# Graph-attention layer with residual norm: honouring the 1e-8 term of the cosine denominator through a data-dependent slow path

A Trainium2 kernel in raw Bass, reviewed for correctness before it was run.

## The reference

~~~python
import numpy as np
import jax
import jax.numpy as jnp
def _softmax(x, axis=-1):
    return jax.nn.softmax(x, axis=axis)
def _gelu(x):
    return jax.nn.gelu(x, approximate=True)
def _silu(x):
    return jax.nn.silu(x)
def _sigmoid(x):
    return jax.nn.sigmoid(x)
def _layernorm(x, axis=-1, eps=1e-05):
    m = jnp.mean(x, axis=axis, keepdims=True)
    v = jnp.var(x, axis=axis, keepdims=True)
    return (x - m) / jnp.sqrt(v + eps)
def _scatter_add(tgt, idx, src, axis=0):
    return tgt.at[idx].add(src)
def _segment_sum(src, seg, n):
    return jax.ops.segment_sum(src, seg, n)
kernel_name = 'mk_adj_resnorm_d1_adj_r2_0559c7'
def setup_inputs(seed: int=0):
    np.random.seed(seed)
    _w = jnp.asarray
    def _rec_inputs():
        import jax
        import jax.numpy as jnp
        _gk = jax.random.key(seed)
        x = -0.0002928 + 1 * jax.random.normal(jax.random.fold_in(_gk, 1), (8192, 256), jnp.float32)
        _w = (1.0 + jnp.arange(8192, dtype=jnp.float32)) ** (-0.5)
        _w = _w / _w.mean()
        _pij = jnp.clip(0.000488281 * _w[:, None] * _w[None, :], 0.0, 1.0)
        _a = jax.random.uniform(jax.random.fold_in(_gk, 2), (8192, 8192)) < _pij
        adj = _a.astype(jnp.int32)
        return (x, adj)
    x, adj = _rec_inputs()
    def _L0_gnn_setup():
        import jax, jax.numpy as jnp
        import numpy as np
        EPS = 1e-08
        key = jax.random.key(seed)
        k1, k2, k3 = jax.random.split(key, 3)
        N, IN_DIM, OUT_DIM = (4096, 256, 256)
        h = jax.random.normal(k1, (N, IN_DIM), dtype=jnp.float32)
        adj = jax.random.randint(k2, (N, N), 0, 2, dtype=jnp.int32)
        W = jax.random.normal(k3, (OUT_DIM, IN_DIM), dtype=jnp.float32) * (1.0 / np.sqrt(IN_DIM))
        return {'h': h, 'adj': adj, 'W': W}
    _L0_gnn_all = _L0_gnn_setup()
    _L0_gnn_in = {k: v for k, v in _L0_gnn_all.items() if k in ('W',)}
    del _L0_gnn_all
    return {'x': x, 'adj': adj, 'L0_gnn_W': _L0_gnn_in['W']}
def reference(x, adj, L0_gnn_W):
    import jax
    import jax.numpy as jnp
    def _L0_gnn_ref(h, adj, W):
        import jax, jax.numpy as jnp
        import numpy as np
        EPS = 1e-08
        Wh = h @ W.T
        N = Wh.shape[0]
        norms = jnp.linalg.norm(Wh, axis=1, keepdims=True)
        sim = Wh @ Wh.T / (norms * norms.T + EPS)
        mask = (adj > 0) | jnp.eye(N, dtype=bool)
        sim_masked = jnp.where(mask, sim, -jnp.inf)
        alpha = jax.nn.softmax(sim_masked, axis=1)
        return alpha @ Wh
    x = _layernorm(x + _L0_gnn_ref(x, adj, L0_gnn_W), axis=-1)
    return x
_drawn_inputs = setup_inputs
def setup_inputs(seed=0):
    import zlib
    import numpy as np
    out = dict(_drawn_inputs(seed))
    spreads = {}
    factors = {}
    for name, (base, spread) in spreads.items():
        noise = np.random.default_rng([zlib.crc32(name.encode()), seed]).standard_normal(out[name].shape)
        drawn = base * np.exp(spread * noise) if base else spread * noise
        out[name] = jnp.asarray(drawn.astype(out[name].dtype))
    for name, factor in factors.items():
        out[name] = (out[name] * factor).astype(out[name].dtype)
    return out
~~~

## The kernel before

This version passed the check below.

~~~python
from contextlib import ExitStack
import numpy as np
import concourse.bass as bass
from concourse import mybir
F32 = mybir.dt.float32
F32R = mybir.dt.float32r
BF16 = mybir.dt.bfloat16
I32 = mybir.dt.int32
U32 = mybir.dt.uint32
ALU = mybir.AluOpType
ACT = mybir.ActivationFunctionType
AX = mybir.AxisListType
P = 128
N = 8192
D = 256
KD = D // P
NT = N // P
NQ = 8
QC = N // NQ
QB = QC // P
BITS = 16
G = P // BITS
RND = 8
PAIRS = 8
TW = D + 2
ONE, RN = D, D + 1
P0 = 8
XR = 4
RING = 8
EPS_LN = 1e-5
TINY = 1e-36
MASKED = -3e38
C_ID, C_BLK, C_PACK, C_LANE = 0, P, P + NT, P + NT + G
C_HALF, C_TINY, C_EPS, C_F = C_LANE + 1, C_LANE + 2, C_LANE + 3, C_LANE + 4
I_BIT, I_DIAG, I_N = 0, BITS, BITS + G
def build(nc, xT, x, adj, wT, cf, ci, out):
    table = nc.dram_tensor("table", (N, TW), F32).ap()
    ctx = ExitStack()
    with ctx:
        def sb(name, shape, dt):
            return ctx.enter_context(nc.sbuf_tensor(name, shape, dt))
        def sem(name):
            return ctx.enter_context(nc.semaphore(name))
        whT = sb("whT", [P, KD, N], F32)
        adj_sb = sb("adj_sb", [P, 2 * NQ - 1, QC], I32)
        mask = sb("mask", [P, NQ, QC], BF16)
        bias = sb("bias", [P, 2, N], BF16)
        gat = sb("gat", [P, PAIRS, 2, TW], F32)
        gT = sb("gT", [P, 2, KD, 2, P], F32)
        prob = sb("prob", [P, 2, 2, P], F32)
        own = sb("own", [P, G], I32)
        keys = sb("keys", [P, G, NT], F32)
        base = sb("base", [P, NT], F32)
        used = sb("used", [P, NT], F32)
        small = sb("small", [P, 3], F32)
        most = sb("most", [1, 2], I32)
        topb = sb("topb", [P, RND], F32)
        topk = sb("topk", [P, G, RND], F32)
        topi = sb("topi", [P, G, RND], I32)
        bits = sb("bits", [P, RND, G, BITS], I32)
        rows = sb("rows", [P, 2, NT], U32)
        rows_now = sb("rows_now", [P, PAIRS, 2], U32)
        xyz = sb("xyz", [P, 4, D], F32)
        stats = sb("stats", [P, 6], F32)
        mv = sb("mv", [P, 2, 2], F32)
        rstd = sb("rstd", [P, 2, 2], F32)
        cf_sb = sb("cf_sb", [P, C_F], F32)
        ci_sb = sb("ci_sb", [P, I_N], I32)
        idb = sb("idb", [P, P], BF16)
        idr = sb("idr", [P, P], F32R)
        packw = sb("packw", [P, G], BF16)
        zeros = sb("zeros", [P, P], BF16)
        wT_sb = mask[:, :, :].rearrange("p q c -> p (q c)").bitcast(F32)[:, 0:KD * D].rearrange("p (k o) -> p k o", k=KD)
        den, count = small[:, 0:2], small[:, 2:3]
        ident = cf_sb[:, C_ID:C_ID + P]
        x_ring = xyz[:, :, :].rearrange("p r (k n) -> p r k n", k=KD)
        unit = prob[:, :, :, :].rearrange("p a b c -> p a (b c)")
        tab = bias[:, 1, :].bitcast(F32)[:, 0:RING * TW].rearrange("p (r w) -> p r w", r=RING)
        junk = gT[:, 0, 0, :, :].rearrange("p b c -> p (b c)")
        ssq, ssg = gT[:, 1, 0, 0, 0:P0], gT[:, 1, 0, 0, P0:2 * P0]
        def bank(name):
            return ctx.enter_context(nc.psum_tensor(name, [P, 512], F32))
        words_ps = [bank("words0"), bank("words1")]
        gT_ps = [bank("gT0"), bank("gT1")]
        s_ps = [bank("s0"), bank("s1")]
        o_ps = [bank("o0"), bank("o1")]
        consts_in = sem("consts_in")
        consts_ready = sem("consts_ready")
        x_in = [sem(f"x_in{k}") for k in range(XR // 2)]
        wh_done = sem("wh_done")
        tab_copied = sem("tab_copied")
        ss_ready = sem("ss_ready")
        r_ready = sem("r_ready")
        unit_ready = sem("unit_ready")
        unitT_done = sem("unitT_done")
        unitT_saved = sem("unitT_saved")
        tab_stored = [sem(f"tab_stored{k}") for k in range(RING // 2)]
        table_ready = sem("table_ready")
        adj_in = [[sem(f"adj_in{a}{q}") for q in range(NQ)] for a in range(2)]
        conv_done = sem("conv_done")
        packed = sem("packed")
        count_ready = sem("count_ready")
        words_read = sem("words_read")
        countT_done = sem("countT_done")
        sel_done = sem("sel_done")
        g_ready = [sem(f"g_ready{k}") for k in range(PAIRS)]
        g_free = [sem(f"g_free{k}") for k in range(PAIRS)]
        gT_done = sem("gT_done")
        gT_saved = sem("gT_saved")
        s_done = sem("s_done")
        prob_ready = sem("prob_ready")
        tile_done = sem("tile_done")
        res_in = [sem("res_in0"), sem("res_in1")]
        y_read = sem("y_read")
        var_ready = sem("var_ready")
        rstd_ready = sem("rstd_ready")
        z_ready = sem("z_ready")
        stored = [sem("stored0"), sem("stored1")]
        dve_step = sem("dve_step")
        pool_step = sem("pool_step")
        def pairs_of(eng, a, tile_no):
            selected = eng.snap(tile_no)
            eng.wait_ge(consts_in, 48)
            eng.wait_ge(sel_done, selected)
            top = eng.value_load(most[0:1, a:a + 1], min_val=1, max_val=NT)
            eng.reg_add(tile_no, tile_no, 1)
            return eng.snap((top + 1) >> 1)
        def wait(eng, s, value):
            if not isinstance(value, int) or value > 0:
                eng.wait_ge(s, value)
        def tiles(eng, body):
            for t in range(3):
                body(t, t % 2)
            with eng.Fori(0, (NT - 6) // 2) as i:
                body(2 * i + 3, 1)
                body(2 * i + 4, 0)
            for t in range(NT - 3, NT):
                body(t, t % 2)
        def buffer(a, b):
            return (b + a * PAIRS // 2) % PAIRS
        def pass_of(r):
            return nc.s_assert_within(r, 0, NT // (2 * PAIRS) - 1, skip_runtime_bounds_check_because="a lane has 64 columns")
        def ring(t):
            return xyz[:, t % 4, :] if isinstance(t, int) else xyz[:, bass.ds(t & 3, 1), :].rearrange("p r d -> p (r d)")
        def adj_part(a, q):
            return adj_sb[:, 2 * NQ - 2 if q == NQ - 1 else a * (NQ - 1) + q, :]
        def half(t):
            return t // 2 if isinstance(t, int) else (t >> 1)
        block = ctx.enter_context(nc.Block())
        @block.sync
        def _(sp):
            sp.dma_start(cf_sb[:, :], cf).then_inc(consts_in, 16)
            sp.dma_start(ci_sb[:, :], ci).then_inc(consts_in, 16)
            sp.dma_start(wT_sb[:, :, :], wT.rearrange("(k p) o -> p k o", p=P)).then_inc(consts_in, 16)
            def load_adj(t, a, q):
                used = NQ * t + q + 1 - (NQ if q == NQ - 1 else 2 * NQ)
                before = 16 * (half(t) + (1 if q >= 2 else a))
                if not isinstance(t, int):
                    used, before = sp.snap(used), sp.snap(before)
                    sp.wait_ge(consts_in, 48)
                wait(sp, conv_done, used)
                if not isinstance(t, int) or t >= 2:
                    sp.wait_ge(adj_in[a if q >= 2 else 1 - a][(q - 2) % NQ], before)
                sp.dma_start(adj_part(a, q), adj[bass.ds(t * P, P), q * QC:(q + 1) * QC]).then_inc(adj_in[a][q], 16)
            def project(i, load):
                for k in range(0, P0, 2):
                    m = P0 * i + k
                    wait(sp, wh_done, m - 2)
                    sp.dma_start(x_ring[:, k % XR:k % XR + 2, :, :].rearrange("p a k n -> p a (k n)"),
                                 xT[m:m + 2, :, :, :].rearrange("a p k n -> p a (k n)")).then_inc(x_in[k % XR // 2], 16)
                    if m >= 4:
                        store(m - 4)
                    if k % 4 == 2 and m < NT - 2:
                        load(k // 4)
            def store(m):
                sp.wait_ge(r_ready, m + 2)
                k = m % RING
                sp.dma_start(table[m * P:(m + 2) * P, :].rearrange("(a p) w -> p a w", p=P), tab[:, k:k + 2, :]).then_inc(tab_stored[k // 2], 16)
            for i in range(P0):
                project(i, lambda h: load_adj(i // 4, i // 4, i % 4 * 2 + h))
            for m in (NT - 4, NT - 2):
                store(m)
            for k in range(RING // 2):
                sp.wait_ge(tab_stored[k], 16 * NT // RING)
            sp.sem_inc(table_ready, 1)
            place = sp.alloc_register("place")
            def load_res(t, a):
                gone = 16 * half(t - 2)
                if isinstance(t, int):
                    to = ring(t)
                else:
                    sp.reg_mov(place, t & 3)
                    at = nc.s_assert_within(sp.snap(place), 0, 3, skip_runtime_bounds_check_because="two bits")
                    to = xyz[:, bass.ds(at, 1), :].rearrange("p r d -> p (r d)")
                wait(sp, y_read, t - 1)
                if not isinstance(t, int) or t >= 4:
                    sp.wait_ge(stored[a], gone)
                sp.dma_start(to, x[bass.ds(t * P, P), :]).then_inc(res_in[a], 16)
            def store_out(t, a):
                sp.wait_ge(z_ready, t + 1)
                sp.dma_start(out[bass.ds(t * P, P), :], ring(t)).then_inc(stored[a], 16)
            load_adj(1, 1, NQ - 1)
            for t in range(2, 8):
                for q in range(NQ):
                    load_adj(t, t % 2, q)
                if t >= 4:
                    load_res(t - 4, t % 2)
            with sp.Fori(4, NT // 2) as i:
                for a in range(2):
                    store_out(2 * i + a - 8, a)
                    for q in range(NQ):
                        load_adj(2 * i + a, a, q)
                    load_res(2 * i + a - 4, a)
            for t in range(NT, NT + 8):
                store_out(t - 8, t % 2)
                if t < NT + 4:
                    load_res(t - 4, t % 2)
            for a in range(2):
                sp.wait_ge(stored[a], 16 * NT // 2)
        @block.gpsimd
        def _(pool):
            pool.memset(gat[:, :, :, :], 0.0).then_inc(consts_ready, 1)
            pool.memset(tab[:, :, ONE:ONE + 1], 1.0).then_inc(pool_step, 1)
            pool.memset(zeros[:, :], 0.0).then_inc(consts_ready, 1)
            def project(i):
                for k in range(P0):
                    m = P0 * i + k
                    pool.sem_clear(pool_step)
                    pool.wait_ge(ss_ready, m + 1)
                    pool.tensor_tensor(ssg[:, k:k + 1], ssq[:, k:k + 1], cf_sb[:, C_TINY:C_TINY + 1], ALU.add).then_inc(pool_step, 1)
                    pool.wait_ge(pool_step, 1)
                    pool.tensor_tensor(tab[:, k % RING, RN:RN + 1], ssg[:, k:k + 1], cf_sb[:, C_HALF:C_HALF + 1], ALU.pow).then_inc(r_ready, 1)
            pool.wait_ge(pool_step, 1)
            pool.wait_ge(consts_in, 48)
            project(0)
            with pool.Fori(1, P0) as i:
                project(i)
            pool.wait_ge(table_ready, 1)
            tile_no = pool.alloc_register("tile_no")
            pool.reg_mov(tile_no, 1)
            uses = [pool.alloc_register(f"uses{k}") for k in range(PAIRS)]
            for u in uses:
                pool.reg_mov(u, 1)
            def gather(a, r, b):
                k = buffer(a, b)
                pool.sem_clear(pool_step)
                pool.wait_ge(g_free[k], pool.snap(uses[k]))
                pool.tensor_copy(rows_now[:, k, :], rows[:, a, bass.ds((r * PAIRS + b) * 2, 2)]).then_inc(pool_step, 1)
                pool.wait_ge(pool_step, 1)
                for s in range(2):
                    pool.indirect_dma_start(
                        out=gat[:, k, s, :], out_offset=None, in_=table,
                        in_offset=bass.IndirectOffsetOnAxis(ap=rows_now[:, k, s:s + 1], axis=0),
                        bounds_check=N - 1, oob_is_err=False).then_inc(g_ready[k], 16)
                pool.reg_add(uses[k], uses[k], 1)
            def inverse_dev(t, a):
                pool.sem_clear(pool_step)
                pool.wait_ge(var_ready, t + 1)
                pool.tensor_tensor(rstd[:, a, 0:1], mv[:, a, 1:2], cf_sb[:, C_EPS:C_EPS + 1], ALU.add).then_inc(pool_step, 1)
                pool.wait_ge(pool_step, 1)
                pool.tensor_tensor(rstd[:, a, 1:2], rstd[:, a, 0:1], cf_sb[:, C_HALF:C_HALF + 1], ALU.pow).then_inc(rstd_ready, 1)
            def tile(t, a):
                if not isinstance(t, int) or t >= 3:
                    inverse_dev(t - 3, 1 - a)
                pairs = pairs_of(pool, a, tile_no)
                def step(r, b):
                    with pool.If(r * PAIRS + b < pairs):
                        gather(a, r, b)
                        if b + 1 < PAIRS:
                            step(r, b + 1)
                with pool.Fori(0, (pairs + (PAIRS - 1)) >> 3) as r:
                    r = pass_of(r)
                    gather(a, r, 0)
                    step(r, 1)
            tiles(pool, tile)
            for t in range(NT - 3, NT):
                inverse_dev(t, t % 2)
        @block.vector
        def _(dve):
            step = [0]
            def restart():
                dve.sem_clear(dve_step)
                step[0] = 0
            def then(ins):
                step[0] += 1
                ins.then_inc(dve_step, 1)
                dve.wait_ge(dve_step, step[0])
            dve.wait_ge(consts_in, 48)
            dve.tensor_copy(idb[:, :], ident).then_inc(consts_ready, 1)
            dve.tensor_copy(idr[:, :], ident).then_inc(consts_ready, 1)
            dve.tensor_copy(packw[:, :], cf_sb[:, C_PACK:C_PACK + G]).then_inc(consts_ready, 1)
            def normalise(m, k):
                dve.wait_ge(r_ready, m + 1)
                wait(dve, unitT_done, m - 1)
                dve.tensor_scalar(unit[:, k % 2, :], tab[:, k, 0:D], tab[:, k, RN:RN + 1], None, ALU.mult).then_inc(unit_ready, 1)
            def project(i):
                for k in range(P0):
                    m = P0 * i + k
                    dve.wait_ge(wh_done, m + 1)
                    wait(dve, tab_stored[k // 2], 16 * i)
                    dve.tensor_copy(tab[:, k, 0:D], s_ps[k % 2][:, 0:D]).then_inc(tab_copied, 1)
                    if not isinstance(m, int) or m >= 2:
                        normalise(m - 2, (k - 2) % P0)
            project(0)
            with dve.Fori(1, P0) as i:
                project(i)
            for m in range(NT - 2, NT):
                normalise(m, m % P0)
            def select_round(a, r):
                dve.max(topb[:, :], base[:, :])
                for g in range(G):
                    last = dve.max(topk[:, g, :], keys[:, g, :])
                then(last)
                dve.tensor_scalar(rows[:, a, bass.ds(r * RND, RND)], topb[:, :], -1.0 / 512, cf_sb[:, C_LANE:C_LANE + 1], ALU.mult, ALU.add)
                then(dve.tensor_copy(topi[:, :, :], topk[:, :, :]))
                then(dve.tensor_tensor(bits[:, :, :, :],
                                       topi[:, :, :].rearrange("p g (s o) -> p s g o", o=1).broadcast_to([P, RND, G, BITS]),
                                       ci_sb[:, I_BIT:I_BIT + BITS].rearrange("p (u v k) -> p u v k", u=1, v=1).broadcast_to([P, RND, G, BITS]),
                                       ALU.bitwise_and))
                then(dve.tensor_scalar(bias[:, a, bass.ds(r * RND * P, RND * P)], bits[:, :, :, :].rearrange("p s g k -> p (s g k)"),
                                       0.0, MASKED, ALU.is_equal, ALU.mult))
            def convert(t, a):
                for q in range(NQ):
                    dve.wait_ge(adj_in[a][q], 16 * (half(t) + 1))
                    wait(dve, packed, NQ * t + q + 1 - NQ)
                    dve.tensor_scalar(mask[:, q, :], adj_part(a, q), 0, None, ALU.is_gt).then_inc(conv_done, 1)
            def make_keys(t, a):
                restart()
                dve.wait_ge(packed, NQ * t + NQ)
                by_block = words_ps[a][:, :].rearrange("p (b g) -> p b g", g=G)
                dve.tensor_copy(own[:, :], words_ps[a][:, bass.ds(t * G, G)])
                then(dve.tensor_reduce(used[:, :], by_block, AX.X, ALU.max))
                here = used[:, bass.ds(t, 1)]
                dve.tensor_tensor(own[:, :], own[:, :], ci_sb[:, I_DIAG:I_DIAG + G], ALU.bitwise_or)
                then(dve.tensor_scalar(here, here, 1.0, None, ALU.add))
                then(dve.tensor_scalar(base[:, :], used[:, :], 0.0, None, ALU.is_gt))
                dve.tensor_reduce(count[:, :], base[:, :], AX.X, ALU.add).then_inc(count_ready, 1)
                then(dve.tensor_tensor(base[:, :], base[:, :], cf_sb[:, C_BLK:C_BLK + NT], ALU.mult))
                then(dve.tensor_tensor(keys[:, :, :], words_ps[a][:, :].rearrange("p (b g) -> p g b", g=G),
                                       base[:, :].rearrange("p (o b) -> p o b", o=1).broadcast_to([P, G, NT]), ALU.add))
                dve.sem_inc(words_read, 1)
                then(dve.tensor_scalar(keys[:, :, bass.ds(t, 1)].rearrange("p g o -> p (g o)"), own[:, :], base[:, bass.ds(t, 1)], None, ALU.add))
            def select(t, a):
                restart()
                if isinstance(t, int) and t == 1:
                    dve.wait_ge(table_ready, 1)
                wait(dve, tile_done, t - 1)
                dve.wait_ge(countT_done, t + 1)
                dve.tensor_reduce(most[0:1, a:a + 1], words_ps[a][0:1, 0:P], AX.X, ALU.max).then_inc(dve_step, 1)
                step[0] += 1
                select_round(a, 0)
                top = dve.value_load(most[0:1, a:a + 1], min_val=1, max_val=NT)
                with dve.If(top > RND):
                    with dve.Fori(1, (top + (RND - 1)) >> 3) as r:
                        r = nc.s_assert_within(r, 1, NT // RND - 1, skip_runtime_bounds_check_because="a lane has 64 columns")
                        restart()
                        then(dve.scalar_tensor_tensor(keys[:, :, :], base[:, :].rearrange("p (o b) -> p o b", o=1).broadcast_to([P, G, NT]),
                                                      topb[:, RND - 1:RND], keys[:, :, :], ALU.is_lt, ALU.mult))
                        then(dve.scalar_tensor_tensor(base[:, :], base[:, :], topb[:, RND - 1:RND], base[:, :], ALU.is_lt, ALU.mult))
                        select_round(a, r)
                dve.sem_inc(sel_done, 1)
            def residual(t, a):
                restart()
                dve.wait_ge(tile_done, t + 1)
                dve.wait_ge(res_in[a], 16 * (half(t) + 1))
                then(dve.reciprocal(den[:, a:a + 1], o_ps[a][:, ONE:ONE + 1]))
                then(dve.scalar_tensor_tensor(ring(t), o_ps[a][:, 0:D], den[:, a:a + 1], ring(t), ALU.mult, ALU.add))
                dve.sem_inc(y_read, 1)
                then(dve.bn_stats(stats[:, :], ring(t)))
                dve.bn_aggr(mv[:, a, :], stats[:, :]).then_inc(var_ready, 1)
            def scale_rows(t, a):
                dve.wait_ge(rstd_ready, t + 1)
                wait(dve, stored[a], 16 * half(t))
                dve.tensor_scalar(ring(t), ring(t), mv[:, a, 0:1], rstd[:, a, 1:2], ALU.subtract, ALU.mult).then_inc(z_ready, 1)
            def tile(t, a):
                select(t, a)
                if not isinstance(t, int) or t >= 4:
                    scale_rows(t - 4, a)
                if not isinstance(t, int) or t >= 2:
                    residual(t - 2, a)
                if not isinstance(t, int) or t + 1 < NT:
                    make_keys(t + 1, 1 - a)
                if not isinstance(t, int) or t + 2 < NT:
                    convert(t + 2, a)
            convert(0, 0)
            make_keys(0, 0)
            convert(1, 1)
            for t in range(4):
                tile(t, t % 2)
            with dve.Fori(2, NT // 2 - 1) as i:
                tile(2 * i, 0)
                tile(2 * i + 1, 1)
            for t in range(NT - 2, NT):
                tile(t, t % 2)
            for t in range(NT, NT + 4):
                scale_rows(t - 4, t % 2)
                if t < NT + 2:
                    residual(t - 2, t % 2)
        @block.scalar
        def _(act):
            def save_unitT(m, k):
                act.wait_ge(unitT_done, m + 1)
                act.activation(whT[:, :, bass.ds(m * P, P)], gT_ps[k % 2][:, 0:D].rearrange("p (k n) -> p k n", k=KD), ACT.Copy).then_inc(unitT_saved, 1)
            def project(i):
                for k in range(P0):
                    m = P0 * i + k
                    act.wait_ge(tab_copied, m + 1)
                    wait(act, ss_ready, m)
                    wait(act, r_ready, m - P0 + 1)
                    act.activation(junk, tab[:, k, 0:D], ACT.Square, accum_out=ssq[:, k:k + 1]).then_inc(ss_ready, 1)
                    if not isinstance(m, int) or m >= 3:
                        save_unitT(m - 3, (k - 3) % P0)
            project(0)
            with act.Fori(1, P0) as i:
                project(i)
            for m in range(NT - 3, NT):
                save_unitT(m, m % P0)
            act.wait_ge(r_ready, NT)
            pair = act.alloc_register("pair")
            act.reg_mov(pair, 1)
            tile_no = act.alloc_register("tile_no")
            act.reg_mov(tile_no, 1)
            act.activation(junk[0:1, 0:1], junk[0:1, 0:1], ACT.Copy).then_inc(prob_ready, 1)
            act.wait_ge(prob_ready, 1)
            def save_gT(b):
                act.wait_ge(gT_done, act.snap(pair))
                act.activation(gT[:, b % 2, :, :, :].rearrange("p k s n -> p (k s n)"), gT_ps[b % 2][:, :], ACT.Copy).then_inc(gT_saved, 1)
            def exps(a, b):
                act.wait_ge(s_done, act.snap(pair))
                for s in range(2):
                    last = act.activation(prob[:, b % 2, s, :], s_ps[b % 2][:, s * P:(s + 1) * P], ACT.Exp, scale=gat[:, buffer(a, b), s, RN:RN + 1])
                last.then_inc(prob_ready, 1)
            def tile(t, a):
                pairs = pairs_of(act, a, tile_no)
                def step(r, b):
                    with act.If(r * PAIRS + b < pairs):
                        save_gT(b)
                        exps(a, b - 1)
                        act.reg_add(pair, pair, 1)
                        if b + 1 < PAIRS:
                            step(r, b + 1)
                        else:
                            with act.If(r * PAIRS + PAIRS == pairs):
                                exps(a, b)
                    with act.Else():
                        exps(a, b - 1)
                with act.Fori(0, (pairs + (PAIRS - 1)) >> 3) as r:
                    with act.If(r > 0):
                        save_gT(0)
                        exps(a, PAIRS - 1)
                    with act.Else():
                        save_gT(0)
                    act.reg_add(pair, pair, 1)
                    step(r, 1)
            for t in range(2):
                tile(t, t % 2)
            with act.Fori(1, NT // 2) as i:
                tile(2 * i, 0)
                tile(2 * i + 1, 1)
        @block.tensor
        def _(pe):
            pe.wait_ge(consts_in, 48)
            pe.wait_ge(consts_ready, 5)
            def unitT(m, k):
                pe.wait_ge(unit_ready, m + 1)
                wait(pe, unitT_saved, m - 1)
                for h in range(KD):
                    last = pe.transpose(gT_ps[k % 2][:, h * P:(h + 1) * P], unit[:, k % 2, h * P:(h + 1) * P], ident)
                last.then_inc(unitT_done, 1)
            def project(i):
                for k in range(P0):
                    m = P0 * i + k
                    pe.wait_ge(x_in[k % XR // 2], 16 * (2 * i + k // XR + 1))
                    wait(pe, tab_copied, m - 1)
                    for h in range(KD):
                        last = pe.matmul(s_ps[k % 2][:, 0:D], x_ring[:, k % XR, h, :], wT_sb[:, h, :], start=(h == 0), stop=(h == KD - 1))
                    last.then_inc(wh_done, 1)
                    if not isinstance(m, int) or m >= 3:
                        unitT(m - 3, (k - 3) % P0)
            project(0)
            with pe.Fori(1, P0) as i:
                project(i)
            for m in range(NT - 3, NT):
                unitT(m, m % P0)
            pe.wait_ge(unitT_saved, NT)
            for k in range(PAIRS):
                pe.matmul(o_ps[0][:, k:k + 1], zeros[:, :], zeros[:, 0:1], start=True, stop=True).then_inc(g_free[k], 1)
            pe.matmul(o_ps[0][:, PAIRS:PAIRS + 1], zeros[:, :], zeros[:, 0:1], start=True, stop=True).then_inc(s_done, 1)
            pair = pe.alloc_register("pair")
            landed = [pe.alloc_register(f"landed{k}") for k in range(PAIRS)]
            pe.reg_mov(pair, 0)
            tile_no = pe.alloc_register("tile_no")
            pe.reg_mov(tile_no, 1)
            for u in landed:
                pe.reg_mov(u, 32)
            def transposes(a, b):
                k = buffer(a, b)
                pe.wait_ge(g_ready[k], pe.snap(landed[k]))
                for s in range(2):
                    for h in range(KD):
                        last = pe.transpose(gT_ps[b % 2][:, (2 * h + s) * P:(2 * h + s + 1) * P].bitcast(F32R),
                                            gat[:, k, s, h * P:(h + 1) * P].bitcast(F32R), idr[:, :])
                last.then_inc(gT_done, 1)
                pe.reg_add(landed[k], landed[k], 32)
            def products(t, a, r, b, n):
                pe.wait_ge(gT_saved, n)
                ps = s_ps[b % 2]
                pe.matmul(ps[:, 0:2 * P], idb[:, :], bias[:, a, bass.ds((r * PAIRS + b) * 2 * P, 2 * P)], start=True, stop=False, skip_group_check=True)
                for s in range(2):
                    for h in range(KD):
                        last = pe.matmul(ps[:, s * P:(s + 1) * P], gT[:, b % 2, h, s, :], whT[:, h, bass.ds(t * P, P)],
                                         start=False, stop=(h == KD - 1), skip_group_check=True)
                last.then_inc(s_done, 1)
            def add_up(a, b, n):
                pe.wait_ge(prob_ready, n)
                for s in range(2):
                    last = pe.matmul(o_ps[a][:, 0:D + 1], prob[:, b % 2, s, :], gat[:, buffer(a, b), s, 0:D + 1], start=False, stop=False, skip_group_check=True)
                last.then_inc(g_free[buffer(a, b)], 1)
            def attend(t, a, pairs):
                wait(pe, y_read, t - 1)
                pe.matmul(o_ps[a][:, 0:D + 2], zeros[:, :], zeros[:, 0:1].broadcast_to([P, D + 2]), start=True, stop=False, skip_group_check=True)
                def finish(r, b):
                    more = not isinstance(t, int) or t + 1 < NT
                    held = buffer(1 - a, 0) in (buffer(a, b), buffer(a, b - 1))
                    products(t, a, r, b, pe.snap(pair))
                    if more and not held:
                        transposes(1 - a, 0)
                    if b >= 1:
                        add_up(a, b - 1, pe.snap(pair))
                    else:
                        with pe.If(pairs > 1):
                            add_up(a, PAIRS - 1, pe.snap(pair))
                    add_up(a, b, pe.snap(pair) + 1)
                    if more and held:
                        transposes(1 - a, 0)
                    pe.reg_add(pair, pair, 1)
                def step(r, b):
                    with pe.If(r * PAIRS + b < pairs):
                        products(t, a, r, b - 1, pe.snap(pair))
                        transposes(a, b)
                        if b >= 2:
                            add_up(a, b - 2, pe.snap(pair))
                        else:
                            with pe.If(r > 0):
                                add_up(a, PAIRS - 1, pe.snap(pair))
                        pe.reg_add(pair, pair, 1)
                        if b + 1 < PAIRS:
                            step(r, b + 1)
                        else:
                            with pe.If(r * PAIRS + PAIRS == pairs):
                                finish(r, b)
                    with pe.Else():
                        finish(r, b - 1)
                with pe.Fori(0, (pairs + (PAIRS - 1)) >> 3) as r:
                    r = pass_of(r)
                    with pe.If(r > 0):
                        products(t, a, pass_of(r - 1), PAIRS - 1, pe.snap(pair))
                        transposes(a, 0)
                        add_up(a, PAIRS - 2, pe.snap(pair))
                        pe.reg_add(pair, pair, 1)
                    step(r, 1)
                pe.matmul(o_ps[a][:, D:D + 2], zeros[:, :], zeros[:, 0:2], start=False, stop=True, skip_group_check=True).then_inc(tile_done, 1)
            def pack(t, a):
                for q in range(NQ):
                    pe.wait_ge(conv_done, NQ * t + q + 1)
                    for b in range(QB):
                        at = (q * QB + b) * G
                        last = pe.matmul(words_ps[a][:, at:at + G], mask[:, q, b * P:(b + 1) * P], packw[:, :], start=True, stop=True)
                    last.then_inc(packed, 1)
            def transpose_count(t, a):
                pe.wait_ge(count_ready, t + 1)
                pe.wait_ge(words_read, t + 1)
                pe.matmul(words_ps[a][0:1, 0:P], count[:, :], ident, start=True, stop=True).then_inc(countT_done, 1)
            def tile(t, a):
                if not isinstance(t, int) or t + 1 < NT:
                    transpose_count(t + 1, 1 - a)
                pairs = pairs_of(pe, a, tile_no)
                if not isinstance(t, int) or t + 2 < NT:
                    pack(t + 2, a)
                attend(t, a, pairs)
            pack(0, 0)
            transpose_count(0, 0)
            pack(1, 1)
            transposes(0, 0)
            pe.reg_add(pair, pair, 1)
            tiles(pe, tile)
def kernel(x, adj, L0_gnn_W):
    from concourse import bacc
    from concourse.bass_utils import run_bass_kernel_spmd
    cf = np.zeros((P, C_F), np.float32)
    lane = np.arange(P)
    cf[:, C_ID:C_ID + P] = np.eye(P)
    cf[:, C_BLK:C_BLK + NT] = (NT - np.arange(NT)) * 65536.0
    cf[lane, C_PACK + lane // BITS] = 2.0 ** (lane % BITS)
    cf[:, C_LANE] = N + lane
    cf[:, C_HALF], cf[:, C_TINY], cf[:, C_EPS] = -0.5, TINY, EPS_LN
    ci = np.zeros((P, I_N), np.int32)
    ci[:, I_BIT:I_BIT + BITS] = 1 << np.arange(BITS)
    ci[lane, I_DIAG + lane // BITS] = 1 << (lane % BITS)
    x, adj, w = np.asarray(x), np.asarray(adj), np.asarray(L0_gnn_W)
    arrays = {
        "xT": np.ascontiguousarray(x.reshape(NT, P, KD, P).transpose(0, 3, 2, 1)),
        "x": np.ascontiguousarray(x),
        "adj": np.ascontiguousarray(adj),
        "wT": np.ascontiguousarray(w.T),
        "cf": cf,
        "ci": ci,
    }
    nc = bacc.Bacc("TRN2", target_bir_lowering=False, num_devices=1)
    args = [nc.dram_tensor(n, a.shape, mybir.dt.from_np(a.dtype), kind="ExternalInput").ap() for n, a in arrays.items()]
    out = nc.dram_tensor("out", (N, D), F32, kind="ExternalOutput").ap()
    build(nc, *args, out)
    return run_bass_kernel_spmd(nc, [arrays], core_ids=[0]).results[0]["out"]
~~~

## The change

The earlier kernel divides by the product of norms and drops the reference's EPS of 1e-8. This version reduces the inverse row norms to one maximum during setup. If any exceeds `FAR`, a `slow` flag makes VectorE rescale each pair of score blocks by 1/(1 + EPS·r_i·r_j) before ScalarE takes the exponential. With ordinary norms the flag is 0, `corrected` is pre-loaded with `PLENTY`, and the main pipeline keeps its old schedule.

~~~diff
--- before.py
+++ after.py
@@ -28,14 +28,19 @@
 XR = 4
 RING = 8
 EPS_LN = 1e-5
 TINY = 1e-36
-MASKED = -3e38
+EPS_SIM = 1e-8
+FAR = 2.0
+FLOOR = -3e20
+PLENTY = NT * (N // P // 2) + 1
+MASKED = -1e30
 C_ID, C_BLK, C_PACK, C_LANE = 0, P, P + NT, P + NT + G
 C_HALF, C_TINY, C_EPS, C_F = C_LANE + 1, C_LANE + 2, C_LANE + 3, C_LANE + 4
 I_BIT, I_DIAG, I_N = 0, BITS, BITS + G
 def build(nc, xT, x, adj, wT, cf, ci, out):
     table = nc.dram_tensor("table", (N, TW), F32).ap()
+    inverse = nc.dram_tensor("inverse", (1, N), F32).ap()
     ctx = ExitStack()
     with ctx:
         def sb(name, shape, dt):
             return ctx.enter_context(nc.sbuf_tensor(name, shape, dt))
@@ -52,9 +57,9 @@
         keys = sb("keys", [P, G, NT], F32)
         base = sb("base", [P, NT], F32)
         used = sb("used", [P, NT], F32)
         small = sb("small", [P, 3], F32)
-        most = sb("most", [1, 2], I32)
+        most = sb("most", [1, 3], I32)
         topb = sb("topb", [P, RND], F32)
         topk = sb("topk", [P, G, RND], F32)
         topi = sb("topi", [P, G, RND], I32)
         bits = sb("bits", [P, RND, G, BITS], I32)
@@ -75,8 +80,10 @@
         ident = cf_sb[:, C_ID:C_ID + P]
         x_ring = xyz[:, :, :].rearrange("p r (k n) -> p r k n", k=KD)
         unit = prob[:, :, :, :].rearrange("p a b c -> p a (b c)")
         tab = bias[:, 1, :].bitcast(F32)[:, 0:RING * TW].rearrange("p (r w) -> p r w", r=RING)
+        r_row = bits[:, 0:1, :, :].rearrange("p s g k -> p (s g k)").bitcast(F32)
+        factor = bits[:, 1:2, :, :].rearrange("p s g k -> p (s g k)").bitcast(F32)
         junk = gT[:, 0, 0, :, :].rearrange("p b c -> p (b c)")
         ssq, ssg = gT[:, 1, 0, 0, 0:P0], gT[:, 1, 0, 0, P0:2 * P0]
         def bank(name):
             return ctx.enter_context(nc.psum_tensor(name, [P, 512], F32))
@@ -109,8 +116,14 @@
         gT_saved = sem("gT_saved")
         s_done = sem("s_done")
         prob_ready = sem("prob_ready")
         tile_done = sem("tile_done")
+        far_ready = sem("far_ready")
+        inverse_in = sem("inverse_in")
+        farT_done = sem("farT_done")
+        mode_ready = sem("mode_ready")
+        row_in = sem("row_in")
+        corrected = sem("corrected")
         res_in = [sem("res_in0"), sem("res_in1")]
         y_read = sem("y_read")
         var_ready = sem("var_ready")
         rstd_ready = sem("rstd_ready")
@@ -258,12 +271,22 @@
                 pool.wait_ge(var_ready, t + 1)
                 pool.tensor_tensor(rstd[:, a, 0:1], mv[:, a, 1:2], cf_sb[:, C_EPS:C_EPS + 1], ALU.add).then_inc(pool_step, 1)
                 pool.wait_ge(pool_step, 1)
                 pool.tensor_tensor(rstd[:, a, 1:2], rstd[:, a, 0:1], cf_sb[:, C_HALF:C_HALF + 1], ALU.pow).then_inc(rstd_ready, 1)
+            pool.wait_ge(mode_ready, 1)
+            slow = pool.value_load(most[0:1, 2:3], min_val=0, max_val=1)
+            with pool.If(slow > 0):
+                pool.dma_start(inverse[0:1, :].rearrange("o (n w) -> (o n) w", w=1), table[:, RN:RN + 1], allow_slow_non_contiguous=True).then_inc(inverse_in, 16)
+                pool.wait_ge(inverse_in, 16)
+            def load_row(t):
+                pool.dma_start(r_row, inverse[0:1, bass.ds(t * P, P)].broadcast_to([P, P])).then_inc(row_in, 16)
             def tile(t, a):
                 if not isinstance(t, int) or t >= 3:
                     inverse_dev(t - 3, 1 - a)
                 pairs = pairs_of(pool, a, tile_no)
+                if not isinstance(t, int) or t >= 1:
+                    with pool.If(slow > 0):
+                        load_row(t - 1)
                 def step(r, b):
                     with pool.If(r * PAIRS + b < pairs):
                         gather(a, r, b)
                         if b + 1 < PAIRS:
@@ -272,8 +295,11 @@
                     r = pass_of(r)
                     gather(a, r, 0)
                     step(r, 1)
             tiles(pool, tile)
+            with pool.If(slow > 0):
+                pool.wait_ge(sel_done, NT + 1)
+                load_row(NT - 1)
             for t in range(NT - 3, NT):
                 inverse_dev(t, t % 2)
         @block.vector
         def _(dve):
@@ -292,8 +318,9 @@
             def normalise(m, k):
                 dve.wait_ge(r_ready, m + 1)
                 wait(dve, unitT_done, m - 1)
                 dve.tensor_scalar(unit[:, k % 2, :], tab[:, k, 0:D], tab[:, k, RN:RN + 1], None, ALU.mult).then_inc(unit_ready, 1)
+                dve.tensor_copy(base[:, bass.ds(m, 1)], tab[:, k, RN:RN + 1])
             def project(i):
                 for k in range(P0):
                     m = P0 * i + k
                     dve.wait_ge(wh_done, m + 1)
@@ -371,19 +398,59 @@
             def scale_rows(t, a):
                 dve.wait_ge(rstd_ready, t + 1)
                 wait(dve, stored[a], 16 * half(t))
                 dve.tensor_scalar(ring(t), ring(t), mv[:, a, 0:1], rstd[:, a, 1:2], ALU.subtract, ALU.mult).then_inc(z_ready, 1)
+            seen = dve.alloc_register("seen")
+            dve.reg_mov(seen, 2)
+            def correct(t, a):
+                with dve.If(slow > 0):
+                    restart()
+                    dve.wait_ge(row_in, 16 * (t + 1))
+                    top = dve.value_load(most[0:1, a:a + 1], min_val=1, max_val=NT)
+                    pairs = dve.snap((top + 1) >> 1)
+                    def one(j, b):
+                        k = (j + a * (PAIRS // 2)) & (PAIRS - 1)
+                        restart()
+                        dve.wait_ge(s_done, dve.snap(seen))
+                        for s in range(2):
+                            r_j = gat[:, bass.ds(k, 1), s, RN:RN + 1].rearrange("p o w -> p (o w)")
+                            ps = s_ps[b][:, s * P:(s + 1) * P]
+                            then(dve.tensor_scalar(factor, r_row, r_j, None, ALU.mult))
+                            then(dve.tensor_scalar(factor, factor, EPS_SIM, 1.0, ALU.mult, ALU.add))
+                            then(dve.reciprocal(factor, factor))
+                            then(dve.tensor_tensor(factor, ps, factor, ALU.mult))
+                            then(dve.tensor_scalar(ps, factor, FLOOR, None, ALU.max))
+                        dve.sem_inc(corrected, 1)
+                        dve.reg_add(seen, seen, 1)
+                    with dve.Fori(0, (pairs + 1) >> 1) as r:
+                        r = nc.s_assert_within(r, 0, NT // 4 - 1, skip_runtime_bounds_check_because="a lane has 64 columns")
+                        one(2 * r, 0)
+                        with dve.If(2 * r + 1 < pairs):
+                            one(2 * r + 1, 1)
             def tile(t, a):
                 select(t, a)
+                if not isinstance(t, int) or t >= 1:
+                    correct(t - 1, 1 - a)
                 if not isinstance(t, int) or t >= 4:
                     scale_rows(t - 4, a)
                 if not isinstance(t, int) or t >= 2:
                     residual(t - 2, a)
                 if not isinstance(t, int) or t + 1 < NT:
                     make_keys(t + 1, 1 - a)
                 if not isinstance(t, int) or t + 2 < NT:
                     convert(t + 2, a)
+            restart()
+            then(dve.tensor_reduce(count[:, :], base[:, :], AX.X, ALU.max))
+            dve.sem_inc(far_ready, 1)
             convert(0, 0)
+            dve.wait_ge(farT_done, 1)
+            then(dve.tensor_reduce(den[0:1, 0:1], o_ps[0][0:1, 0:P], AX.X, ALU.max))
+            then(dve.tensor_scalar(most[0:1, 2:3], den[0:1, 0:1], FAR, None, ALU.is_gt))
+            slow = dve.value_load(most[0:1, 2:3], min_val=0, max_val=1)
+            dve.sem_inc(mode_ready, 1)
+            dve.sem_inc(corrected, 1)
+            with dve.If(slow == 0):
+                dve.sem_inc(corrected, PLENTY)
             make_keys(0, 0)
             convert(1, 1)
             for t in range(4):
                 tile(t, t % 2)
@@ -391,8 +458,10 @@
                 tile(2 * i, 0)
                 tile(2 * i + 1, 1)
             for t in range(NT - 2, NT):
                 tile(t, t % 2)
+            dve.sem_inc(sel_done, 1)
+            correct(NT - 1, (NT - 1) % 2)
             for t in range(NT, NT + 4):
                 scale_rows(t - 4, t % 2)
                 if t < NT + 2:
                     residual(t - 2, t % 2)
@@ -426,8 +495,9 @@
                 act.wait_ge(gT_done, act.snap(pair))
                 act.activation(gT[:, b % 2, :, :, :].rearrange("p k s n -> p (k s n)"), gT_ps[b % 2][:, :], ACT.Copy).then_inc(gT_saved, 1)
             def exps(a, b):
                 act.wait_ge(s_done, act.snap(pair))
+                act.wait_ge(corrected, act.snap(pair))
                 for s in range(2):
                     last = act.activation(prob[:, b % 2, s, :], s_ps[b % 2][:, s * P:(s + 1) * P], ACT.Exp, scale=gat[:, buffer(a, b), s, RN:RN + 1])
                 last.then_inc(prob_ready, 1)
             def tile(t, a):
@@ -485,8 +555,10 @@
             pe.wait_ge(unitT_saved, NT)
             for k in range(PAIRS):
                 pe.matmul(o_ps[0][:, k:k + 1], zeros[:, :], zeros[:, 0:1], start=True, stop=True).then_inc(g_free[k], 1)
             pe.matmul(o_ps[0][:, PAIRS:PAIRS + 1], zeros[:, :], zeros[:, 0:1], start=True, stop=True).then_inc(s_done, 1)
+            pe.wait_ge(far_ready, 1)
+            pe.matmul(o_ps[0][0:1, 0:P], count[:, :], ident, start=True, stop=True).then_inc(farT_done, 1)
             pair = pe.alloc_register("pair")
             landed = [pe.alloc_register(f"landed{k}") for k in range(PAIRS)]
             pe.reg_mov(pair, 0)
             tile_no = pe.alloc_register("tile_no")
~~~

## The check

The check is the build for the chip, then a run in the instruction-level simulator with its race detector on. The run must end, and the outputs must be finite and agree with the reference within bounds. The ways it can end:

A. it passes
B. a data race: two accesses to the same memory (SBUF, PSUM or DRAM) that nothing orders, a PSUM bank conflict among them
C. a semaphore race: a wait that different increments can meet, or an increment or clear that is not ordered with a wait and can change what the wait sees
D. deadlock or hang: instructions wait on each other for ever, whether the build finds the cycle, the simulator stops, or the run times out
E. NaN or inf turns up in an output or on the way
F. wrong values: finite, but they differ from the reference by more than the check allows
G. a read of memory that was never written or still holds another tile's data, or an access out of bounds
H. the build refuses the kernel: no space, an operand or instruction that the hardware rules do not allow, or a check of the builder such as low-precision accumulation
I. the chip stops the program with an error

## The review, before the run

**Which path runs.** Wh rows have 256 roughly unit-normal entries, so norms are near 16 and r is near 0.06, far below `FAR = 2.0`. `slow` is 0. The slow bodies must build, but the check executes only the additions outside them, such as the setup additions, the flag and the extra `corrected` wait.

**`corrected` counts.** The fast path leaves it at 1 + 2049 = 2050. ScalarE waits for `pair`, which starts at 1 and grows by at most 64·32 = 2048, so every wait is met. Only VectorE increments it, in program order. Safe, provided the builder accepts an increment of 2049.

**Setup handshake.** VectorE raises `far_ready`, converts tile 0, then waits on `farT_done`. PE waits for `unitT_saved`, then `far_ready`, then writes `o_ps[0][0:1, 0:P]`. Pool waits on `mode_ready`. There is no cycle: PE needs `conv_done` only after `farT_done`, and the projection drains without any of the new semaphores.

**`o_ps[0]`.** VectorE reads it after `farT_done`. PE next writes it in `attend(0)`, behind `sel_done`, which VectorE raises later. Safe.

**`count`, `den`, `most[2]`.** `count` is waited through `then` before `far_ready`, and rewritten only after `farT_done`. `den` and `most` also go through `then` before `value_load` and `mode_ready`. Safe.

**`dve_step`.** The skipped `correct` body changes the Python-side count. Every later user (`residual`, `make_keys`, `select`) begins with `restart()`. Safe.

**`tab[:, k, RN]`.** Pool overwrites it eight blocks later, behind `ss_ready`, then `tab_copied`. That VectorE instruction follows the new copy in program order. Safe.

**Numerics.** `MASKED = -1e30` times r is still about -6e28, so exp gives 0. The omitted EPS is negligible at these norms.

**`base`: least trust.** `normalise` now ends with `dve.tensor_copy(base[:, bass.ds(m, 1)], tab[:, k, RN:RN + 1])`. This copy carries no increment. After the tail loop over m = 62 and 63 comes `restart()`, which is only a `sem_clear`, and then `then(dve.tensor_reduce(count[:, :], base[:, :], AX.X, ALU.max))`. The `then` wait follows the reduction, so it does not protect what the reduction reads.

Look for an indirect order. The last waits before the reduction are in `normalise(63)`: `r_ready >= 64` and `unitT_done >= 62`. The latter proves PE consumed unit 61, so the `tensor_scalar` of `normalise(61)` is complete. That covers base columns up to 60, because the column-61 copy is issued after that `tensor_scalar`. Nothing VectorE has waited on proves columns 61, 62 or 63 are written. Column 63's copy is the engine instruction directly in front of the reduction.

The Trainium skill's page on VectorE's performance modes says the pipeline drain does not make a same-engine read-after-write safe. It reports stale reads between consecutive operations with no semaphore.

The rest of the kernel follows that rule. `make_keys`, `residual` and `select_round` put a `then` wait on every producer before its reader, and in-order completion covers earlier writes. ScalarE even waits on its own `ss_ready` before reusing `junk`. On VectorE the code leaves a same-engine write-after-read unguarded: `count` reading `base` before `base` is multiplied. The new read of `base` is the one executed VectorE read-after-write without a wait.

A race detector that tracks completion by semaphores should report `tensor_copy` against `tensor_reduce` on `base`. The value would probably come out right in a sequential simulation, since the maximum is far below 2. The objection would therefore be a race rather than a wrong result. Putting the final base copy through `then` after `restart()` would close it.

**Build risks.** The `allow_slow_non_contiguous` argument, the increment of 2049 and the extra long-lived registers cannot be confirmed from the earlier code. Most other new operand forms resemble ones that built before.

A 24%, B 62%, C 3%, D 2%, E 1%, F 1%, G 1%, H 5%, I 1%

Forecast: B

## The result

The version failed with a data race.

~~~text
RaceCondition: Single-core race (core 0)
READ(base) without proper synchronization with prior op WRITE(base) which is DVE instruction #191, but this READ is only synchronized with DVE instructions through #190.
Prior Instruction I-2930 : DVE TensorCopy out=[dt.float32@base_set:R[DVE_tmp_2933][[64, 128], [1, 1]]] in=[dt.float32@bias_set+5643:[[8192, 128], [1, 1]]] 
Current Instruction I-2947 : DVE TensorReduce out=[dt.float32@small_set+2:[[3, 128], [1, 1]]] in=[dt.float32@base_set:[[64, 128], [1, 64]]] op=AluOpType.max axis=AxisListType.X  update:S[dve_step]++1
~~~

## The repair

A later version passed the same check. Against the failing version:

~~~diff
--- before.py
+++ after.py
@@ -117,6 +117,7 @@
         s_done = sem("s_done")
         prob_ready = sem("prob_ready")
         tile_done = sem("tile_done")
+        r_kept = sem("r_kept")
         far_ready = sem("far_ready")
         inverse_in = sem("inverse_in")
         farT_done = sem("farT_done")
@@ -319,7 +320,7 @@
                 dve.wait_ge(r_ready, m + 1)
                 wait(dve, unitT_done, m - 1)
                 dve.tensor_scalar(unit[:, k % 2, :], tab[:, k, 0:D], tab[:, k, RN:RN + 1], None, ALU.mult).then_inc(unit_ready, 1)
-                dve.tensor_copy(base[:, bass.ds(m, 1)], tab[:, k, RN:RN + 1])
+                dve.tensor_copy(base[:, bass.ds(m, 1)], tab[:, k, RN:RN + 1]).then_inc(r_kept, 1)
             def project(i):
                 for k in range(P0):
                     m = P0 * i + k
@@ -401,12 +402,17 @@
                 dve.tensor_scalar(ring(t), ring(t), mv[:, a, 0:1], rstd[:, a, 1:2], ALU.subtract, ALU.mult).then_inc(z_ready, 1)
             seen = dve.alloc_register("seen")
             dve.reg_mov(seen, 2)
+            row_loads = dve.alloc_register("row_loads")
+            dve.reg_mov(row_loads, 16)
             def correct(t, a):
                 with dve.If(slow > 0):
                     restart()
-                    dve.wait_ge(row_in, 16 * (t + 1))
+                    loaded = dve.snap(row_loads)
+                    dve.wait_ge(consts_in, 48)
+                    dve.wait_ge(row_in, loaded)
                     top = dve.value_load(most[0:1, a:a + 1], min_val=1, max_val=NT)
                     pairs = dve.snap((top + 1) >> 1)
+                    dve.reg_add(row_loads, row_loads, 16)
                     def one(j, b):
                         k = (j + a * (PAIRS // 2)) & (PAIRS - 1)
                         restart()
@@ -439,6 +445,7 @@
                 if not isinstance(t, int) or t + 2 < NT:
                     convert(t + 2, a)
             restart()
+            dve.wait_ge(r_kept, NT)
             then(dve.tensor_reduce(count[:, :], base[:, :], AX.X, ALU.max))
             dve.sem_inc(far_ready, 1)
             convert(0, 0)
~~~

## Which parts matter

Each of these was run through the same check:

- only the part of the repair at lines 120 to 120 (from `far_ready = sem("far_ready")`) of the failing version: failed with a data race, as before
- only the part of the repair at lines 404 to 404 (from `def correct(t, a):`) of the failing version: failed with a data race, as before
- the repair without its part at lines 322 to 322 (from `dve.tensor_copy(base[:, bass.ds(m, 1)], tab[:, k, RN:RN + 1])`) of the failing version: deadlocked ("DeadlockException: Deadlock detected! / simulate(): machine quiescent with 10 timeline(s) still parked — deadlock: /   core 0 I-202: parked on SemWait { wait: SyncWait { sync_type: semaphore, id: 132, ant_name: Some("conv_done"), wait_mode: sem_ge_imm, wait_value: Some(8), wait_reg: None }, receive_overhead_ns: 0 }")
- the repair without its part at lines 407 to 410 (from `dve.wait_ge(row_in, 16 * (t + 1))`) of the failing version: passed the check
- the repair without its part at lines 442 to 442 (from `then(dve.tensor_reduce(count[:, :], base[:, :], AX.X, ALU.max))`) of the failing version: failed with a data race, as before

## Why

**The unguarded write.** The change adds one line at the end of `normalise`: `dve.tensor_copy(base[:, bass.ds(m, 1)], tab[:, k, RN:RN + 1])`. It increments no semaphore. After setup, VectorE reads all 64 columns with `then(dve.tensor_reduce(count[:, :], base[:, :], AX.X, ALU.max))`. Between the last copy and that read stand only `dve.reg_mov(seen, 2)` and `restart()`, whose sole instruction is `dve.sem_clear(dve_step)`; neither is a wait. The wait inside `then` comes after the reduction, so it protects readers of `count` and not the read of `base`.

**The numbers.** Count VectorE's engine instructions from 1.

- The constants take three copies.
- `project(0)` takes 8 copies out of PSUM and six `normalise` calls of two instructions each, so 20.
- Each of the seven trips of `dve.Fori(1, P0)` takes 8 × 3 = 24, so 168.
- The sum is 3 + 20 + 168 = 191.

Instruction #191 is therefore the last one of the last trip: the `base` copy of `normalise(61)`, with slot (7 − 2) % 8 = 5. The message agrees. `bias[:, 1, :]` starts at float 4096, and 4096 + 5·258 + 257 = 5643 is the offset printed for the source.

**Why through #190.** The tail calls `normalise(62)` and `normalise(63)`. The latter waits for `unitT_done` at 62. PE can have raised that only after the `tensor_scalar` of `normalise(61)` had incremented `unit_ready`, and that instruction is #190. `r_ready` at 64 reaches back only to the PSUM copy of block 63, #189. Nothing VectorE waits on before the reduction depends on #191. The copies of columns 62 and 63, #193 and #195, are uncovered for the same reason; the tool stopped at the first.

**What removes it.** Three lines act together: the declaration of `r_kept`, `.then_inc(r_kept, 1)` on the copy, and `dve.wait_ge(r_kept, NT)` before the reduction. The copies run 6 + 56 + 2 = 64 times, which is `NT`, and nothing else increments or clears `r_kept`. The wait passes only when all 64 have completed. This is a real ordering, not a silenced check.

The runs bear this out:

- The declaration alone still races.
- Without the wait, the race remains.
- With the wait but without the increment, the run deadlocks. In code order `dve.wait_ge(r_kept, NT)` stands before `convert(0, 0)`, the first code that increments `conv_done`. VectorE can never pass it, so `conv_done` stays at 0. The parked wait for 8 fits SyncE's `load_adj(1, 1, NQ - 1)`, where 8 + 7 + 1 − 8 = 8. The message names no engine, so that match is by arithmetic.

**What is unrelated.** The edits inside `correct` (`loaded`, the `consts_in` wait, the `reg_add`) can be left out and the check passes. The `row_loads` register alone leaves the race. No run leaves out the register while keeping the other lines, but without the `correct` edits nothing uses it.

**Not settled.** If `slow` is 0, as the norms imply, the bodies under `slow > 0` are not executed. Whether the old or the new `row_in` wait is right there is not shown. A cheaper repair, a semaphore wait on the last copy only, is not run.

## On a chip

It could do harm: the Trainium skill's page "VectorE: DVE Perf Modes" reports stale data measured on trn2 when one Vector instruction reads what the one directly before it wrote with no semaphore, and column 63's copy is directly before the reduction. A stale column would put whatever `base` held earlier into the maximum that sets `slow`. That exact pair of instructions is not measured there, the page says one intervening Vector instruction removed the effect (which would spare columns 61 and 62), and the reduction reads column 63 last, so the harm is possible rather than shown.

## The review in hindsight

The review was right in both letter and place. The deciding step was to list what VectorE had waited on before the reduction, instead of trusting program order: "The latter proves PE consumed unit 61, so the `tensor_scalar` of `normalise(61)` is complete. That covers base columns up to 60". The tool's boundary is exactly there: instruction #190 is that `tensor_scalar` and #191 is the copy to column 61.

It also saw that `restart()` is only a clear and that the `then` wait comes on the wrong side of the read. Its build worries did not come true, since the repaired version keeps the `PLENTY` increment and the slow DMA argument and passes.

Its suggested fix, a `then` on the final copy, differs from the repair's counted semaphore and was not run.

## What to carry to other kernels

When a change adds a write to a stage that runs many times and a reader on the same engine, find the wait or explicit drain that proves the last write complete before the read; program order does not, and neither does a wait placed after the reader. An instruction issued after the one that signals is not covered by that signal: here the wait proved #190 and missed #191. When a counted semaphore is added, count increments over every trip against the wait, since the run with the wait but no increment deadlocked.
